# A change to a kernel

A Trainium2 kernel in raw Bass. Each change is traced through the code before it is run; then its result is given, and at the end why.

## The inputs

From the reference program:

~~~python
kernel_name = 'mk_flamingo_gated_d2_seqx_r4_20b055'
~~~

The reference program's inputs, by name, type and shape:

~~~text
x: float32 [8, 256, 512]
ctx_2048: float32 [8, 256, 512]
mask_SxS2_bc0: bool [256, 256]
mask_BxS2_bk0: bool [8, 256]
g_xattn: float32 [2]
g_ffn: float32 [2]
L0_xattn_Wq: float32 [512, 512]
L0_xattn_bq: float32 [512]
L0_xattn_Wk: float32 [128, 512]
L0_xattn_bk: float32 [128]
L0_xattn_Wv: float32 [128, 512]
L0_xattn_bv: float32 [128]
L0_xattn_Wo: float32 [512, 512]
L0_xattn_bo: float32 [512]
L0_ffn_w_fc: float32 [2048, 512]
L0_ffn_w_proj: float32 [512, 2048]
L1_xattn_Wq: float32 [512, 512]
L1_xattn_Wg: float32 [512, 512]
L1_xattn_bg: float32 [512]
L1_xattn_Wkv: float32 [1024, 512]
L1_xattn_Wo: float32 [512, 512]
L1_ffn_w12: float32 [8, 512, 512]
L1_ffn_w3: float32 [8, 512, 256]
L1_ffn_router_w: float32 [8, 512]
L1_ffn_expert_bias: float32 [8]
L1_ffn_sw1: float32 [2048, 512]
L1_ffn_sw2: float32 [2048, 512]
L1_ffn_sw3: float32 [512, 2048]
~~~

## The kernel

This version passes the check below. Parts that the changes do not touch are left out, as marked.

~~~python
from contextlib import ExitStack
import concourse.bass as bass
from concourse import mybir
F32 = mybir.dt.float32
F16 = mybir.dt.float16
U8 = mybir.dt.uint8
I32 = mybir.dt.int32
ALU = mybir.AluOpType
ACT = mybir.ActivationFunctionType
AX_X = mybir.AxisListType.X
P = 128
B, S, D = 8, 256, 512
TILES = B * S // P
# ... lines 14 to 16 left out
STK = 64
H1, HD1 = 16, 32
F0 = 2048
FS, E, FR = 2048, 8, 256
TOP = 2
NT = (B * S * TOP - E) // P + E
CH = 256
# ... lines 24 to 34 left out
def flamingo(nc, a, out, phases="ABCD"):
    with ExitStack() as ctx:
# ... lines 37 to 59 left out
        bank = [ctx.enter_context(nc.psum_tensor(f"bank{i}", [P, 512], F32)) for i in range(8)]
# ... lines 61 to 176 left out
        m8 = sb("m8", [P, 2, S], U8, stack=early)
        pad8 = sb("pad8", [B, S], U8, stack=early)
        padf = sb("padf", [B, S], stack=early)
# ... lines 180 to 226 left out
        env = dict(locals())
        phase(phase_d)
def phase_a(nc, a, env):
    sem, bank, bank16, X, ident, ident16, tg = (env[k] for k in (
        "sem", "bank", "bank16", "X", "ident", "ident16", "tg"))
    wfc, wpj, scale, raw6, raw4, cut4, m8, pad8, padf = (env[k] for k in (
        "wfc", "wpj", "scale", "raw6", "raw4", "cut4", "m8", "pad8", "padf"))
    ctx_hi, ctx_lo, x_tiles, ctx_tiles = (env[k] for k in ("ctx_hi", "ctx_lo", "x_tiles", "ctx_tiles"))
    st = ExitStack()
    def sb(name, shape, dt=F32):
        return env["sb"](name, shape, dt, stack=st)
    KV = G0 * HD0
    NEG, ONE = 3 * HD0, 3 * HD0 + 1
    wqh = sb("a_wqh", [P, KC, D], F16)
    wql = sb("a_wql", [P, KC, D], F16)
    woh = sb("a_woh", [P, KC, D], F16)
    wol = sb("a_wol", [P, KC, D], F16)
    wkvh = sb("a_wkvh", [P, KC, 2 * KV], F16)
    wkvl = sb("a_wkvl", [P, KC, 2 * KV], F16)
    XTh = sb("a_xTh", [P, KC, 2, 2 * P], F16)
    XTl = sb("a_xTl", [P, KC, 2, 2 * P], F16)
    CTh = sb("a_cTh", [P, KC, 2, 2 * P], F16)
    CTl = sb("a_cTl", [P, KC, 2, 2 * P], F16)
    NST = 3
    stage = sb("a_stage", [P, NST, D])
    tern = sb("a_tern", [P, 2, D], F16)
    fbuf = sb("a_fbuf", [P, 2, D])
    fcut = sb("a_fcut", [P, 2, 2, D], F16)
    stats = sb("a_stats", [P, 2, 6])
    mv = sb("a_mv", [P, 2, 2])
    ve = sb("a_ve", [P, 2])
    rstd = sb("a_rstd", [P, 2])
    nmean = sb("a_nmean", [P, 2])
    hold = sb("a_hold", [P, 1])
    mhalf = sb("a_mhalf", [P, 2])
    part = sb("a_part", [P, 32])
    sums = sb("a_sums", [P, 2])
    ones = sb("a_ones", [P, P])
    unround = sb("a_unround", [P, 1])
    NB = 2 * D + 2 * KV
    bias = sb("a_bias", [2, NB], F16)
    brow = sb("a_brow", [1, NB])
    blow = sb("a_blow", [1, NB], F16)
    ones2 = sb("a_ones2", [2, P], F16)
    bias_of = {"q": slice(0, D), "kv": slice(D, D + 2 * KV), "o": slice(D + 2 * KV, NB)}
    madd = sb("a_madd", [P, 2, S], F16)
    maddT = sb("a_maddT", [P, 2, S], F16)
    pad = sb("a_pad", [P, 2, B, 2])
    qs = sb("a_qs", [P, 2, H0, STK], F16)
    qT = sb("a_qT", [P, 2, H0 // 2, S], F16)
    ks = sb("a_ks", [P, 2, G0, 3, STK], F16)
    kn, kp = ks[:, :, :, 0, :], ks[:, :, :, 1, :]
    kT = sb("a_kT", [P, 2, 2 * G0, S], F16)
    VW = 2 * HD0 + 1
    vv = sb("a_v", [P, 3, 2, G0, VW], F16)
    mx = sb("a_mx", [P, 2, 2, 2, H0 // 4])
    nmx = sb("a_nmx", [P, 2, 2, H0 // 2], F16)
    nT = sb("a_nT", [H0 // 2, 2, 2 * P], F16)
    NP = 4
    prob = sb("a_prob", [P, 2, D])
    ph = sb("a_ph", [P, NP, D], F16)
    pl = sb("a_pl", [P, NP, D], F16)
    rec = sb("a_rec", [P, 2, 2, 8])
    on = sb("a_on", [P, 2, 2, D])
# ... lines 291 to 297 stand in the diff
    k_bin, k_bhi, k_blo, k_bias = (sem("k_" + n) for n in ("bias_in", "bias_hi", "bias_lo", "bias"))
    x_in = [sem(f"n_x{i}") for i in range(3)]
    c_in = [sem(f"n_c{i}") for i in range(2)]
    w_in, o_in, g_tr, g_hi, g_lo = (sem("g_" + n) for n in ("in", "wo_in", "tr", "hi", "lo"))
    o_hi, o_lo, o_tp = (sem("o_" + n) for n in ("hi", "lo", "turned"))
    n_ch, n_var, n_rstd, n_nm, n_nrm, n_half = (sem("n_" + n) for n in (
        "chain", "var", "rstd", "nmean", "normed", "half"))
    c_hi, c_lo, c_wr, x_hi, x_lo = (sem("n_" + n) for n in ("chi", "clo", "cwritten", "xhi", "xlo"))
    c_tp = [sem(f"n_cturned{i}") for i in range(2)]
    x_tp = [sem(f"n_xturned{i}") for i in range(2)]
    s_in = [sem(f"t_in{i}") for i in range(NST)]
    t_use, t_mag, t_part, t_tot, t_red, t_ch = (sem("t_" + n) for n in (
        "use", "mag", "part", "tot", "red", "chain"))
    t_tp = [sem(f"t_turned{i}") for i in range(2)]
    NS = 2 * G0 * 2
    LAG = 3
    BST, BAV, BS, BM = 0, 2, 4, 6
    PQ, PK = (10, 14), (12, 16)
    TURN0, TURN1 = 19, 0
    NEG0, NEG1 = 18, 4
    OTURN, OUT = 5, (7, 8)
    NORM = LAG + 8
    NPIECE = 32
    ROUND = 12582912.0
    SUM_AT = [1, 5, 9, 13, 17, 21, 25, 29]
    CUT_AT = [1, 6, 11, 17, 23, 28]
    LAST_AT = [1, 3, 5, 7, 9, 11, 13, 15, 17, 19, 21, 23, 25, 27]
    def which(m):
        u = m % 16
        return u // 8, 4 * (m // 16) + 2 * (u // 4 % 2) + u % 2, u // 2 % 2
    def summed(b, n):
        if b < 4 and n in SUM_AT:
            return 8 * b + SUM_AT.index(n)
    def cut_piece(b, n):
        if 4 <= b < 7 and n in CUT_AT:
            return 6 * (b - 4) + CUT_AT.index(n)
        if b == 7 and n in LAST_AT:
            return 18 + LAST_AT.index(n)
    def xt_count(f):
        return 64 * (f // 2 + f % 2)
    def ct_count(f):
        return 64 * (f // 2 + 1)
    def bodies(body):
        for b in range(B):
            body(b, b % 2, b < B - 1, b < B - 2)
    def wpiece(i):
        if i < 16:
            return a["L0_ffn_w_fc"][i * P:(i + 1) * P, :]
        r, c = (i - 16) // 4, (i - 16) % 4
        return a["L0_ffn_w_proj"][r * P:(r + 1) * P, c * D:(c + 1) * D]
    def whome(i):
        if i < 16:
            return wfc[:, i // 4, :, (i % 4) * P:(i % 4 + 1) * P]
        r, c = (i - 16) // 4, (i - 16) % 4
        return wpj[:, 4 * c:4 * c + 4, r * P:(r + 1) * P]
    with nc.Block() as block:
        @block.sync
        def _(sp):
            def load_ctx(f):
                if f == 1:
                    sp.wait_ge(c_lo, 2)
                if f >= 2:
                    sp.wait_ge(x_lo, 2 * (f - 1))
                for t in range(2):
                    sp.dma_start(fbuf[:, t, :], ctx_tiles[:, 2 * f + t, :]).then_inc(c_in[t], 16)
            def place_ctx(f):
                if f >= 2:
                    sp.wait_ge(ev["KV1"], f - 1)
                for t in range(2):
                    sp.wait_ge(c_lo, 2 * f + t + 1)
                    cols = slice(t * P, (t + 1) * P)
                    sp.dma_start_transpose(CTh[:, :, f % 2, cols], fcut[:, t, 0, :]).then_inc(c_tp[f % 2], 16)
                    sp.dma_start_transpose(CTl[:, :, f % 2, cols], fcut[:, t, 1, :]).then_inc(c_tp[f % 2], 16)
                for t in range(2):
                    rows = slice((2 * f + t) * P, (2 * f + t + 1) * P)
                    sp.dma_start(ctx_hi[rows, :], fcut[:, t, 0, :]).then_inc(c_wr, 16)
                    sp.dma_start(ctx_lo[rows, :], fcut[:, t, 1, :]).then_inc(c_wr, 16)
            def place_x(f):
                if f >= 2:
                    sp.wait_ge(ev["Q1"], f - 1)
                for t in range(2):
                    sp.wait_ge(x_lo, 2 * (f - 1) + t + 1)
                    cols = slice(t * P, (t + 1) * P)
                    sp.dma_start_transpose(XTh[:, :, f % 2, cols], fcut[:, t, 0, :]).then_inc(x_tp[f % 2], 16)
                    sp.dma_start_transpose(XTl[:, :, f % 2, cols], fcut[:, t, 1, :]).then_inc(x_tp[f % 2], 16)
            def load_piece(l):
                if l >= NST:
                    sp.wait_ge(t_use, l - NST + 1)
                sp.dma_start(stage[:, l % NST, :], wpiece(l % NPIECE)).then_inc(s_in[l % NST], 16)
            def place_maxima(b, h):
                sp.wait_ge(ev["nc"], 2 * b + h + 1)
                for half in range(2):
# ... lines 390 to 395 stand in the diff
            sp.dma_start(X[:, 0:2, :], x_tiles[:, 0:2, :]).then_inc(x_in[0], 16)
            load_ctx(0)
            sp.dma_start(raw6[:, 0:4, :], a["L0_xattn_Wq"].rearrange("(r p) c -> p r c", p=P)).then_inc(w_in, 16)
            sp.dma_start(raw6[:, 4, :], a["L0_xattn_Wk"]).then_inc(w_in, 16)
            sp.dma_start(raw6[:, 5, :], a["L0_xattn_Wv"]).then_inc(w_in, 16)
            for what, c in (("q", 0), ("k", D), ("v", D + KV), ("o", D + 2 * KV)):
                w = a["L0_xattn_b" + what].rearrange("(a n) -> a n", a=1)
                sp.dma_start(brow[:, c:c + w.shape[1]], w).then_inc(k_bin, 16)
            sp.dma_start(m8[:, :, :], a["mask_SxS2_bc0"].rearrange("(t p) k -> p t k", p=P)).then_inc(k_in, 16)
            sp.dma_start(pad8[:, :], a["mask_BxS2_bk0"]).then_inc(k_in, 16)
            sp.dma_start(X[:, 2:4, :], x_tiles[:, 2:4, :]).then_inc(x_in[1], 16)
            sp.wait_ge(k_blo, 1)
            sp.dma_start(bias[1:2, :], blow[:, :]).then_inc(k_bias, 16)
            place_ctx(0)
            load_ctx(1)
            sp.dma_start(raw4[:, :, :], a["L0_xattn_Wo"].rearrange("(r p) c -> p r c", p=P)).then_inc(o_in, 16)
            place_ctx(1)
            sp.dma_start(X[:, 4:16, :], x_tiles[:, 4:16, :]).then_inc(x_in[2], 16)
            place_x(1)
            load_ctx(2)
            for r in range(KC):
                sp.wait_ge(o_lo, r + 1)
                sp.dma_start_transpose(woh[:, :, r * P:(r + 1) * P], cut4[:, r, 0, :]).then_inc(o_tp, 16)
                sp.dma_start_transpose(wol[:, :, r * P:(r + 1) * P], cut4[:, r, 1, :]).then_inc(o_tp, 16)
            place_ctx(2)
            sp.wait_ge(g_tr, 2)
# ... lines 422 to 427 stand in the diff
            for b in range(B):
                f = b + 3
# ... lines 430 to 435 stand in the diff
                        place_ctx(f)
                    if b + 1 < B and n == NEG0 + 1:
                        place_maxima(b + 1, 0)
                    if f < B and n == 22:
                        place_x(f)
                    i = summed(b, n)
                    if i is not None:
                        load_piece(i + NST)
                    i = cut_piece(b, n)
                    if i is not None:
                        place_piece(i)
                        if NPIECE + i + NST < 2 * NPIECE:
                            load_piece(NPIECE + i + NST)
            for i in range(2):
                sp.wait_ge(t_tp[i], 16 * NPIECE // 2)
            sp.wait_ge(c_wr, 64 * B)
        @block.tensor
        def _(pe):
            pe.sem_inc(ev["AV"], 4)
            def wait(n, b, count=1, per=1):
                pe.wait_ge(ev[n], b * per + count)
            def project(dst, xh, xl, w_h, w_l, b, tt, n, what):
                x = slice(tt * P, (tt + 1) * P)
                for k in range(KC):
                    env["three"](dst, xh[:, k, b % 2, x], xl[:, k, b % 2, x], w_h[:, k, :], w_l[:, k, :], k == 0, False)
                if b == 0:
                    pe.wait_ge(k_bhi, 1)
                    pe.wait_ge(k_bias, 16)
                nc.tensor.matmul(dst, ones2[:, :], bias[:, bias_of[what]], start=False, stop=True).then_inc(ev[n], 1)
            def q_of(b, tt):
                if tt:
# ... lines 467 to 473 stand in the diff
                    wait("x0", b - 3)
                project(bank[BM][:, :], XTh, XTl, wqh, wql, b, tt, f"Q{tt}", "q")
            def kv_of(b, tt):
                if tt:
                    wait("lv0", b)
                else:
                    pe.wait_ge(c_tp[b % 2], ct_count(b))
                    if b:
                        wait("ck", b - 1, 4, 4)
                    if b >= 3:
                        wait("x1", b - 3)
                project(bank[BM + 1][:, 0:2 * KV], CTh, CTl, wkvh, wkvl, b, tt, f"KV{tt}", "kv")
            def turn_q(b, tt, h):
                if h == 0 and tt == 0:
                    wait("lq0", b)
                    wait("lq1", b)
                    if b:
                        wait("nc", b - 1, 1, 2)
                else:
                    wait("cq", b, 2 * h + tt, 4)
                for j in range(8):
                    c = qs[:, tt, 16 * h + 2 * j:16 * h + 2 * j + 2, :].rearrange("p h c -> p (h c)")
                    last = nc.tensor.transpose(bank16(BM)[:, j * P:(j + 1) * P], c, ident16[:, :])
                last.then_inc(ev["tq"], 1)
            def turn_k(b, tt, h):
                if h == 0 and tt == 0:
                    wait("lk0", b)
                    wait("lk1", b)
                    wait("lv1", b)
                else:
                    wait("ck", b, 2 * h + tt, 4)
                for j in range(8):
                    c = ks[:, tt, 4 * h + j // 2, 1 - j % 2:3 - j % 2, :].rearrange("p d c -> p (d c)")
                    last = nc.tensor.transpose(bank16(BM + 1)[:, j * P:(j + 1) * P], c, ident16[:, :])
                last.then_inc(ev["tk"], 1)
            def scores(b, par, m):
                tt, g, half = which(m)
                bk = bank[BS + m % 2]
# ... lines 512 to 518 stand in the diff
                for r in range(2):
                    last = nc.tensor.matmul(bk[:, r * S:(r + 1) * S], qT[:, par, 2 * g + r, tt * P:(tt + 1) * P],
                                            kT[:, par, 2 * g + half, :], start=False, stop=True,
                                            skip_group_check=True)
                last.then_inc(ev["S"], 1)
            def turn_maxima(b, h):
                wait("nm", b, h + 1, 2)
                for tt in range(2):
                    last = nc.tensor.transpose(bank16(BM)[0:H0 // 2, tt * P:(tt + 1) * P], nmx[:, h, tt, :], ident16[:, :])
                last.then_inc(ev["nt"], 1)
            def turned_scores(b, par, n):
                g, half, kc = n // 4, n // 2 % 2, n % 2
                bk = bank[BST + n % 2]
                wait("E", b, n + 1, NS)
                if n % 16 == 0:
                    wait(f"ng{n // 16}", b, 32, 32)
                if half == 0:
                    nc.tensor.matmul(bk[:, :].rearrange("p (r k) -> p r k", r=2), ident16[:, :],
                                     maddT[:, kc, :].unsqueeze(1).broadcast_to([P, 2, S]), start=True, stop=True)
                nc.tensor.matmul(bk[:, :], kT[:, par, 2 * g + half, kc * P:(kc + 1) * P],
                                 qT[:, par, 2 * g:2 * g + 2, :].rearrange("p r q -> p (r q)"),
                                 start=False, stop=True, skip_group_check=True).then_inc(ev["ST"], 1)
            def times_v(b, n):
                g, half, kc = n // 4, n // 2 % 2, n % 2
                if n % 8 == 0:
                    wait("ON", b, g // 2 + 1, G0 // 2)
                wait("L", b, n + 3, NS)
                into = bank[BAV + g // 2 % 2]
                for r in range(2):
                    for qt in range(2):
                        c = (((qt * 2 + g % 2) * 2 + r) * 2 + half) * (HD0 + 1)
                        q = slice((2 * r + qt) * P, (2 * r + qt + 1) * P)
                        first = n % 8 == 0 and r == 0 and qt == 0
                        nc.tensor.matmul(into[:, c:c + HD0 + 1], ph[:, n % NP, q], vv[:, b % 3, kc, g, 0:HD0 + 1],
                                         start=first, stop=False, skip_group_check=True)
                        nc.tensor.matmul(into[:, c:c + HD0], ph[:, n % NP, q], vv[:, b % 3, kc, g, HD0 + 1:VW],
                                         start=False, stop=False, skip_group_check=True)
                        last = nc.tensor.matmul(into[:, c:c + HD0 + 1], pl[:, n % NP, q], vv[:, b % 3, kc, g, 0:HD0 + 1],
                                                start=False, stop=(kc == 1), skip_group_check=True)
                last.then_inc(ev["AV"], 1)
            def turn_output(b):
                wait("ON", b, G0 // 2 + 2, G0 // 2)
                for tt in range(2):
                    for k in range(KC):
                        last = nc.tensor.transpose(bank[BM + tt][:, k * P:(k + 1) * P], on[:, b % 2, tt, k * P:(k + 1) * P],
                                                   ident[:, :])
                    last.then_inc(ev[f"To{tt}"], 1)
            def output(b, tt):
                if b == 0 and tt == 0:
                    pe.wait_ge(o_tp, 16 * 2 * KC)
                wait(f"lO{tt}", b)
                for k in range(KC):
                    env["three"](bank[BM + tt][:, :], oTh[:, tt, k, :], oTl[:, tt, k, :], woh[:, k, :], wol[:, k, :],
                                 k == 0, False)
                nc.tensor.matmul(bank[BM + tt][:, :], ones2[:, :], bias[:, bias_of["o"]], start=False,
                                 stop=True).then_inc(ev[f"O{tt}"], 1)
            for t in range(2):
                pe.wait_ge(n_nrm, t + 1)
                for k in range(KC):
                    last = nc.tensor.transpose(bank[t][:, k * P:(k + 1) * P], stage[:, t, k * P:(k + 1) * P], ident[:, :])
                last.then_inc(g_tr, 1)
            pe.wait_ge(w_in, 48)
            for k in range(KC):
                for r in range(4):
                    last = nc.tensor.transpose(bank[2 + k][:, r * P:(r + 1) * P], raw6[:, r, k * P:(k + 1) * P], ident[:, :])
                last.then_inc(g_tr, 1)
            for h in range(2):
                for k in range(2):
                    for r in range(2):
                        c = (2 * k + r) * P
                        last = nc.tensor.transpose(bank[6 + h][:, c:c + P], raw6[:, 4 + r, (2 * h + k) * P:(2 * h + k + 1) * P],
                                                   ident[:, :])
                last.then_inc(g_tr, 1)
            pe.wait_ge(g_lo, 8)
            q_of(0, 0)
            pe.wait_ge(k_pad, 1)
            for t in range(2):
                last = nc.tensor.transpose(bank[0][:, t * B:(t + 1) * B], padf[:, t * P:(t + 1) * P], ident[0:B, 0:B])
            last.then_inc(k_tr, 1)
            pe.wait_ge(k_m, 1)
            for k in range(2):
                for t in range(2):
                    last = nc.tensor.transpose(bank16(1)[:, k * S + t * P:k * S + (t + 1) * P],
                                               madd[:, t, k * P:(k + 1) * P], ident16[:, :])
            last.then_inc(k_tr, 1)
            kv_of(0, 0)
            q_of(0, 1)
            kv_of(0, 1)
            for h in range(2):
                for tt in range(2):
                    turn_q(0, tt, h)
                    turn_k(0, tt, h)
            for m in range(NS):
                if m in (2, 10):
                    q_of(1, m // 8)
                if m in (6, 14):
                    kv_of(1, m // 8)
# ... lines 616 to 627 stand in the diff
                if b == 4:
                    wait("ck", b + 1, 2, 4)
                    pe.wait_ge(t_part, 1)
                    nc.tensor.matmul(bank[BM + 1][:, 0:2], ones[:, :], sums[:, :], start=True,
                                     stop=True).then_inc(t_tot, 1)
                for n in range(NS):
                    if n == 0:
                        wait("lv0", b)
                        wait("lv1", b)
                    turned_scores(b, par, n)
                    if n >= LAG:
                        times_v(b, n - LAG)
                    elif b:
# ... lines 641 to 657 stand in the diff
                            wait("ck", b + 1, 4, 4)
                        wait("nc", b, 2, 2)
                        if b >= 2:
                            wait("x1", b - 2)
                        turn_output(b - 1)
                    if b and n in OUT:
                        output(b - 1, OUT.index(n))
                    if more and n == NEG0:
                        if more2:
                            wait("lq1", b + 2)
                        elif b:
                            wait("x0", b - 1)
                        turn_maxima(b + 1, 0)
                    if not more2:
                        continue
                    for tt in range(2):
                        if n == PQ[tt]:
# ... lines 675 to 682 stand in the diff
            for n in range(NS - LAG, NS):
                times_v(B - 1, n)
            turn_output(B - 1)
            for tt in range(2):
                output(B - 1, tt)
        @block.scalar
        def _(act):
            act.sem_inc(ev["E"], 2)
            def wait(n, b, count=1, per=1):
# ... lines 692 to 699 stand in the diff
                  .then_inc(ev[f"hq{tt}"], 1)
            def high_kv(b, tt):
                wait(f"KV{tt}", b)
                if b:
                    wait("tk", b - 1, tt + 3, 4)
                k4 = bank[BM + 1][:, 0:KV].rearrange("p (g c) -> p g c", g=G0).unsqueeze(2).broadcast_to([P, G0, 2, HD0])
                p4, n4 = (t[:, tt, :, 0:3 * HD0].rearrange("p g (r c) -> p g r c", r=3)[:, :, 0:3:2, :] for t in (kp, kn))
                nc.scalar.activation(vv[:, b % 3, tt, :, 0:HD0], bank[BM + 1][:, KV:2 * KV].rearrange("p (g c) -> p g c", g=G0),
                                     ACT.Copy).then_inc(ev[f"hv{tt}"], 1)
                if b == 0:
                    act.wait_ge(k_ch, 2)
                nc.scalar.activation(ks[:, tt, :, 0:2, ONE], pad[:, tt, b:b + 1, :].broadcast_to([P, G0, 2]), ACT.Copy)
                nc.scalar.activation(p4, k4, ACT.Copy)
                nc.scalar.activation(n4, k4, ACT.Copy, scale=-1.0).then_inc(ev[f"hk{tt}"], 1)
            def take_maxima(b, h):
                wait("nt", b, h + 1, 2)
                if b:
                    act.wait_ge(ev[f"ng{h}"], 32 * b)
                nc.scalar.activation(nT[:, h, :], bank16(BM)[0:H0 // 2, 0:2 * P], ACT.Copy).then_inc(ev["nc"], 1)
            def high_output(b):
                for tt in range(2):
                    wait(f"To{tt}", b)
                    nc.scalar.activation(oTh[:, tt], bank[BM + tt][:, :].rearrange("p (k c) -> p k c", k=KC), ACT.Copy)\
                      .then_inc(ev[f"hO{tt}"], 1)
            def normal(f, t):
                act.wait_ge(n_nm, f + 1)
                if f:
                    act.wait_ge(c_lo, 2 * f + 2)
                dst = fbuf[:, t, :] if f else stage[:, t, :]
                nc.scalar.activation(dst, X[:, 2 * f + t, :], ACT.Identity, bias=nmean[:, t:t + 1],
                                     scale=rstd[:, t:t + 1]).then_inc(n_nrm, 1)
            def absolute(i):
                act.wait_ge(s_in[i % NST], 16 * (i // NST) + 16)
                if i >= 2:
                    act.wait_ge(t_use, i - 1)
                nc.scalar.activation(tern[:, i % 2, :], stage[:, i % NST, :], ACT.Abs,
                                     accum_out=part[:, i:i + 1]).then_inc(t_use, 1)
            def sign(i):
                act.wait_ge(t_mag, i + 1)
                if i >= 2:
                    act.wait_ge(t_tp[i % 2], 16 * (i // 2))
                else:
                    act.wait_ge(t_use, NPIECE - 1 + i)
                nc.scalar.activation(tern[:, i % 2, :], stage[:, (NPIECE + i) % NST, :], ACT.Sign,
                                     bias=unround[:, 0:1]).then_inc(t_use, 1)
            act.wait_ge(k_bin, 64)
            nc.scalar.activation(bias[0:1, :], brow[:, :], ACT.Copy).then_inc(k_bhi, 1)
            normal(0, 0)
            normal(0, 1)
            for g in range(8):
                act.wait_ge(g_tr, g + 1)
                if g < 2:
                    dst, src = XTh[:, :, 0, g * P:(g + 1) * P], bank[g][:, :].rearrange("p (k c) -> p k c", k=KC)
                elif g < 6:
                    dst, src = wqh[:, g - 2, :], bank[g][:, :]
                else:
                    dst, src = wkvh[:, 2 * (g - 6):2 * (g - 6) + 2, :], bank[g][:, :].rearrange("p (k c) -> p k c", k=2)
                nc.scalar.activation(dst, src, ACT.Copy).then_inc(g_hi, 1)
            for tt in range(2):
                high_q(0, tt)
                high_kv(0, tt)
            normal(1, 0)
            normal(1, 1)
            for tt in range(2):
# ... lines 764 to 769 left out
            def body(b, par, more, more2):
                for n in range(NS):
                    wait("ST", b, n + 1, NS)
                    act.wait_ge(ev["AV"], b * NS + n + 1)
                    wait("L", b, n + 1, NS)
# ... lines 775 to 784 left out
                    if more and n == NEG0:
# ... lines 786 to 798 left out
        def _(pool):
# ... lines 800 to 807 left out
            def ctx_high(f, t):
# ... lines 809 to 811 left out
                elif f:
# ... lines 813 to 853 left out
            def body(b, par, more, more2):
                for n in range(NS):
                    pool.wait_ge(ev["E"], b * NS + n + 3)
# ... lines 857 to 866 left out
        def _(dve):
            for n, credit in (("ON", 2), ("M", 2)):
                dve.sem_inc(ev[n], credit)
            def wait(n, b, count=1, per=1):
                dve.wait_ge(ev[n], b * per + count)
# ... lines 872 to 903 left out
            def low_q(b, tt):
                wait(f"hq{tt}", b)
                nc.vector.scalar_tensor_tensor(out=qs[:, tt, :, 2 * HD0:3 * HD0],
                                               in0=bank[BM][:, :].rearrange("p (h c) -> p h c", h=H0), scalar=HD0 ** -0.5,
                                               in1=qs[:, tt, :, 0:HD0], op0=ALU.mult, op1=ALU.subtract)\
                  .then_inc(ev[f"lq{tt}"], 1)
# ... lines 910 to 919 left out
            def take(b, tt, h, what):
                dst, src, n, c = (qT, BM, "tq", "cq") if what == "q" else (kT, BM + 1, "tk", "ck")
                wait(n, b, 2 * h + tt + 1, 4)
                nc.vector.tensor_copy(dst[:, b % 2, 8 * h:8 * h + 8, tt * P:(tt + 1) * P],
                                      bank16(src).rearrange("p (j q) -> p j q", j=8)).then_inc(ev[c], 1)
            def maxima(b, m):
                tt, g, half = which(m)
                h = m // 16
                wait("S", b, m + 1, NS)
                nc.vector.tensor_reduce(mx[:, h, tt, half, 2 * (g % 4):2 * (g % 4) + 2],
                                        bank[BS + m % 2][:, :].rearrange("p (r k) -> p r k", r=2), AX_X, ALU.max)\
                  .then_inc(ev["M"], 1)
                if m % 16 == 15:
                    wait("M", b, m + 3, NS)
                    if b:
                        wait("nt", b - 1, h + 1, 2)
                    nc.vector.tensor_scalar(nmx[:, h, :, :].rearrange("p t e -> p (t e)"),
                                            mx[:, h].rearrange("p t e j -> p (t e j)"), -1.0, None, ALU.mult)\
                      .then_inc(ev["nm"], 1)
            def normalise(link, b, p):
                wait("AV", b, 8 * p + 8 + NP, NS)
# ... lines 941 to 945 left out
                nc.vector.tensor_tensor(on[:, b % 2, :, p * P:(p + 1) * P].rearrange("p t (h c) -> p t h c", h=8),
                                        o[:, :, :, 0:HD0],
                                        rec[:, p % 2].unsqueeze(3).broadcast_to([P, 2, 8, HD0]), ALU.mult)\
                  .then_inc(ev["ON"], 1)
            def low_output(b):
                for tt in range(2):
                    wait(f"hO{tt}", b)
                    nc.vector.tensor_tensor(oTl[:, tt], bank[BM + tt][:, :].rearrange("p (k c) -> p k c", k=KC),
                                            oTh[:, tt], ALU.subtract).then_inc(ev[f"lO{tt}"], 1)
            def residual(b):
                for tt in range(2):
                    wait(f"O{tt}", b)
                    nc.vector.scalar_tensor_tensor(out=X[:, 2 * b + tt, :], in0=bank[BM + tt][:, :], scalar=tg[:, 0:1],
                                                   in1=X[:, 2 * b + tt, :], op0=ALU.mult, op1=ALU.add)\
                      .then_inc(ev[f"x{tt}"], 1)
            klink = Chain(dve, k_ch)
            nc.vector.memset(qs[:, :, :, :], 0.0)
            nc.vector.memset(ks[:, :, :, :, :], 0.0)
            klink(nc.vector.memset(mx[:, :, :, :, :], 0.0))
            nc.vector.memset(qs[:, :, :, ONE:ONE + 1], 1.0)
            nc.vector.memset(kp[:, :, :, NEG:NEG + 1], 1.0)
            nc.vector.memset(kn[:, :, :, NEG:NEG + 1], -1.0)
            nc.vector.memset(vv[:, :, :, :, HD0:HD0 + 1], 1.0)
            moments(0)
            mean(0)
            nc.vector.memset(ones2[:, :], 1.0)
            dve.wait_ge(k_bhi, 1)
            nc.vector.tensor_tensor(blow[:, :], brow[:, :], bias[0:1, :], ALU.subtract).then_inc(k_blo, 1)
            for g in range(8):
                dve.wait_ge(g_hi, g + 1)
                if g < 2:
                    cols = slice(g * P, (g + 1) * P)
                    dst, hi, src = XTl[:, :, 0, cols], XTh[:, :, 0, cols], bank[g][:, :].rearrange("p (k c) -> p k c", k=KC)
                elif g < 6:
                    dst, hi, src = wql[:, g - 2, :], wqh[:, g - 2, :], bank[g][:, :]
                else:
                    k = slice(2 * (g - 6), 2 * (g - 6) + 2)
                    dst, hi, src = wkvl[:, k, :], wkvh[:, k, :], bank[g][:, :].rearrange("p (k c) -> p k c", k=2)
                nc.vector.tensor_tensor(dst, src, hi, ALU.subtract).then_inc(g_lo, 1)
            dve.wait_ge(k_in, 32)
            nc.vector.tensor_scalar(padf[:, :], pad8[:, :], MASKED, None, ALU.mult).then_inc(k_pad, 1)
            nc.vector.tensor_scalar(madd[:, :, :], m8[:, :, :], MASKED, None, ALU.mult).then_inc(k_m, 1)
            dve.wait_ge(k_tr, 1)
            nc.vector.tensor_scalar(pad[:, :, :, 0], bank[0][:, 0:2 * B].rearrange("p (t b) -> p t b", t=2), -1.0, None,
                                    ALU.mult)
            klink(nc.vector.tensor_copy(pad[:, :, :, 1], bank[0][:, 0:2 * B].rearrange("p (t b) -> p t b", t=2)))
            dve.wait_ge(k_tr, 2)
            klink(nc.vector.tensor_copy(maddT[:, :, :], bank16(1)[:, 0:2 * S].rearrange("p (t q) -> p t q", t=2)))
            moments(1)
            mean(1)
            for tt in range(2):
                low_q(0, tt)
                low_kv(0, tt)
            for h in range(2):
                for tt in range(2):
                    take(0, tt, h, "q")
                    take(0, tt, h, "k")
            for m in range(NS):
                if m == 4:
                    moments(2)
                if m == 8:
                    mean(2)
                if m in (4, 12):
# ... lines 1009 to 1016 stand in the diff
            def body(b, par, more, more2):
                link = Chain(dve, ev["ch"], b * PER)
                if b == 4:
                    scales()
                for n in range(NS):
                    if b and n == 3:
                        normalise(old[0], b - 1, G0 // 2 - 1)
                    if n >= NORM and (n - NORM) % 8 == 0:
                        normalise(link, b, (n - NORM) // 8)
                    if b and n == OTURN + 1:
                        low_output(b - 1)
                    if b and n == OUT[1] + 1:
                        residual(b - 1)
                    if b + 3 < B and n == 4:
                        moments(b + 3)
                    if b + 3 < B and n == 8:
                        mean(b + 3)
                    if cut_piece(b, n) is not None:
# ... lines 1035 to 1042 stand in the diff
                        if n == PQ[tt] + 1:
# ... lines 1044 to 1051 stand in the diff
                    nc.vector.reduce_sum(sums[:, :], part[:, :].rearrange("p (m u) -> p m u", m=2), AX_X).then_inc(t_part, 1)
            old = [None]
            bodies(body)
            normalise(old[0], B - 1, G0 // 2 - 1)
            low_output(B - 1)
            residual(B - 1)
    st.close()
def phase_b(nc, a, env):
    sem, bank, X, ident, tg = (env[k] for k in ("sem", "bank", "X", "ident", "tg"))
    wfc, wpj, scale, fx, fcut, cwh, cwl = (env[k] for k in ("wfc", "wpj", "scale", "fx", "fcut", "cwh", "cwl"))
    xch, xcl, CTh, CTl, c_ct, ctx_hi, ctx_lo = (env[k] for k in ("xch", "xcl", "CTh", "CTl", "c_ct", "ctx_hi", "ctx_lo"))
    st = ExitStack()
    def sb(name, shape, dt=F32):
        return env["sb"](name, shape, dt, stack=st)
    NH = F0 // D
    HC = F0 // P
    LEAD = 4
    XTh = sb("b_xTh", [P, KC, LEAD * P], F16)
    XTl = sb("b_xTl", [P, KC, LEAD * P], F16)
    fstats = sb("b_fstats", [P, LEAD, 6])
    fmv = sb("b_fmv", [P, LEAD, 2])
    fve = sb("b_fve", [P, LEAD, 2])
    frs = sb("b_frs", [P, LEAD, 2, 2])
    fq = sb("b_fq", [P, LEAD, 3])
    h32 = sb("b_h", [P, 2, F0])
    hcut = sb("b_hcut", [P, 2, 2, F0], F16)
    hTh = sb("b_hTh", [P, 2, HC, P], F16)
    hTl = sb("b_hTl", [P, 2, HC, P], F16)
    stats = sb("b_stats", [P, 2, NH, 6])
    mv = sb("b_mv", [P, 2, 2])
    ve = sb("b_ve", [P, 2])
    rs = sb("b_rs", [P, 2, 2])
    hq = sb("b_hq", [P, 2, 3])
    mhalf = sb("b_mh", [P, 1])
    NG, RG = 5 * KC, 3
    craw = sb("b_craw", [P, RG, 4, P])
    wkv = a["L1_xattn_Wkv"]
    cw = [a["L1_xattn_Wq"], a["L1_xattn_Wg"], wkv[0:D, :], wkv[D:2 * D, :], a["L1_xattn_Wo"]]
    ORDER = [2, 3, 0, 1, 4]
    w_in = [sem(f"w_in{i}") for i in range(RG)]
    w_tr, w_hi, w_lo = (sem("w_" + n) for n in ("tr", "hi", "lo"))
    def group(g):
        return ORDER[g // KC], g % KC
    hold = sb("b_hold", [P, 1])
    b_mh, b_ch, f_var, f_rs, f_nm, f_xn, f_cl, f_hi, f_lo = (sem("bf_" + n) for n in (
        "half", "chain", "var", "rstd", "nmean", "normed", "clipped", "hi", "lo"))
    f_tp = [sem(f"bf_turned{i}") for i in range(LEAD)]
    b_up, b_ge, b_var, b_rs, b_nm, b_xn, b_cl, b_hi, b_lo, b_dn, b_out = (sem("b_" + n) for n in (
        "up", "gelu", "var", "rstd", "nmean", "normed", "clipped", "hi", "lo", "down", "out"))
    b_tp = [sem(f"b_turned{i}") for i in range(2)]
    UP, ACC = 0, 4
    WITHIN = (128.0 - 1e-6) / 128.0
    CNEXT = 13
    with nc.Block() as block:
        @block.sync
        def _(sp):
            def load_weight(g):
                if g >= RG:
                    sp.wait_ge(w_tr, g - RG + 1)
                w, k = group(g)
                sp.dma_start(craw[:, g % RG], cw[w][:, k * P:(k + 1) * P].rearrange("(r p) c -> p r c", p=P))\
                  .then_inc(w_in[g % RG], 16)
            def place_front(f):
                sp.wait_ge(f_lo, f + 1)
# ... lines 1116 to 1420 left out
def phase_c(nc, a, env):
    sem, bank, X, ident, tg = (env[k] for k in ("sem", "bank", "X", "ident", "tg"))
# ... lines 1423 to 1451 left out
    ev = {n: sem("c_" + n) for n in names}
# ... lines 1453 to 1459 left out
    with nc.Block() as block:
# ... lines 1461 to 1530 left out
        def _(pe):
            pe.wait_ge(c_one, 1)
            def wait(n, b):
                pe.wait_ge(ev[n], b + 1)
# ... lines 1535 to 1550 left out
            for b in range(B):
# ... lines 1552 to 1586 left out
                for tt in range(2):
                    wait(f"lG{tt}", b)
                    for c in range(KC):
                        qT = qq[:, c // 2, (c % 2) * 2 * P + tt * P:(c % 2) * 2 * P + (tt + 1) * P]
                        dst = bank[2 + tt][:, c * AW:(c + 1) * AW] if c < 3 else bank[6 + tt][:, 0:AW]
                        last = nc.tensor.matmul(dst, qT, kv[:, c, :], start=True, stop=True)
# ... lines 1593 to 1627 left out
            def wait(n, b):
                dve.wait_ge(ev[n], b + 1)
# ... lines 1630 to 1701 left out
def phase_d(nc, a, env):
    sem, bank, X, ident, tg, three = (env[k] for k in ("sem", "bank", "X", "ident", "tg", "three"))
# ... lines 1704 to 1709 left out
    NS = FS // CH
# ... lines 1711 to 1713 left out
    LAST = NS - 1
# ... lines 1715 to 1752 left out
    before = sb("r_before", [P, TILES, E], F32, rst)
# ... lines 1754 to 1808 left out
    for c in range(2, NS):
# ... lines 1810 to 1848 left out
        for tt in range(TPB):
# ... lines 1850 to 1871 left out
        for tt in range(TPB):
# ... lines 1873 to 1883 left out
    with nc.Block() as block:
# ... lines 1885 to 1961 left out
        def _(pe):
# ... lines 1963 to 2033 left out
            for s in range(NS * SPC):
# ... lines 2035 to 2046 left out
                elif s % SPC == 0 and s:
# ... lines 2048 to 2065 left out
            pe_down(pe, NS * SPC - 1)
        @block.scalar
        def _(act):
# ... lines 2069 to 2087 left out
            for s in range(NS * SPC):
# ... lines 2089 to 2107 left out
        def _(dve):
# ... lines 2109 to 2220 left out
            for s in range(NS * SPC):
# ... lines 2222 to 2229 left out
                elif s and s % JC == 0 and s != LAST * SPC:
# ... lines 2231 to 2268 left out
            finish(NS * BPC - 1)
# ... lines 2270 to 2275 left out
def kernel(**inputs):
# ... lines 2277 to 2286 left out
    out = nc.dram_tensor("out_x", (B, S, D), F32, kind="ExternalOutput").ap()
# ... lines 2288 to 2290 left out
~~~

## The check

Each version is built for the chip and then run in the instruction-level simulator with its race detector on. The run must end, and the outputs must be finite and agree with the reference within bounds. A version can fail by a data race, a semaphore race, a deadlock, NaN or inf, wrong values, a read of memory that it has not written, or a refusal by the build. The simulator fills memory that was never written with NaN and refuses most reads of bytes that still belong to an earlier tile.

## Change 1, to the kernel above

~~~diff
--- before.py
+++ after.py
@@ -291,7 +291,7 @@
     oTh = sb("a_oTh", [P, 2, KC, P], F16)
     oTl = sb("a_oTl", [P, 2, KC, P], F16)
     names = ("Q0", "Q1", "KV0", "KV1", "hq0", "hq1", "lq0", "lq1", "hk0", "hk1",
-             "lk0", "lk1", "hv0", "hv1", "lv0", "lv1", "tq", "tk", "cq", "ck", "S", "M", "nm",
+             "lk0", "lk1", "hv0", "hv1", "lv0", "lv1", "tq", "tq0", "tq1", "tk", "cq", "ck", "S", "M", "nm",
              "nt", "nc", "ng0", "ng1", "ST", "E", "L", "AV", "ON", "To0", "To1", "hO0", "hO1", "lO0", "lO1", "O0", "O1", "x0", "x1", "ch")
     ev = {n: sem("a_" + n) for n in names}
     k_in, k_ch, k_pad, k_tr, k_m = (sem("k_" + n) for n in ("in", "chain", "pad", "tr", "mask"))
@@ -390,6 +390,16 @@
                     r = 4 * HD0 * half + NEG
                     sp.dma_start(qT[r:r + 1, b % 2, 8 * h:8 * h + 8, :], nT[8 * half:8 * half + 8, h, :])\
                       .then_inc(ev[f"ng{h}"], 16)
+            def place_q(b, h):
+                if b >= 2:
+                    sp.wait_ge(ev["ST"], NS * (b - 2) + 16 * (h + 1))
+                for tt in range(2):
+                    sp.wait_ge(ev[f"lq{tt}"], b + 1)
+                    for u in range(2):
+                        p0 = 8 * h + 4 * u
+                        sp.dma_start_transpose(qT[:, b % 2, p0:p0 + 4, tt * P:(tt + 1) * P],
+                                               qs[:, tt, 2 * p0:2 * p0 + 8, :].rearrange("p h c -> p (h c)"))\
+                          .then_inc(ev[f"tq{h}"], 16)
             def place_piece(i):
                 sp.wait_ge(t_use, NPIECE + i + 1)
                 sp.dma_start_transpose(whome(i), tern[:, i % 2, :]).then_inc(t_tp[i % 2], 16)
@@ -422,6 +432,7 @@
             for l in range(NST):
                 load_piece(l)
             sp.wait_ge(o_tp, 16 * 2 * KC)
+            place_q(1, 0)
             place_maxima(0, 0)
             place_x(2)
             place_maxima(0, 1)
@@ -430,6 +441,10 @@
                 if f < B:
                     load_ctx(f)
                 for n in range(NS):
+                    if b + 1 < B and n == 0:
+                        place_q(b + 1, 1)
+                    if b + 2 < B and n == TURN0 + 1:
+                        place_q(b + 2, 0)
                     if b and n == NEG1 + 1:
                         place_maxima(b, 1)
                     if f < B and n == 10:
@@ -467,7 +482,7 @@
                     wait("lq0", b)
                 elif b:
                     pe.wait_ge(x_tp[b % 2], xt_count(b))
-                    wait("cq", b - 1, 4, 4)
+                    pe.wait_ge(ev["cq"], 4)
                 if tt == 0 and b >= 2:
                     wait("nc", b - 2, 2, 2)
                 if tt == 0 and b >= 3:
@@ -512,7 +527,10 @@
                 wait("M", b, m + 1, NS)
                 if m % 16 == 0:
                     wait("ck", b, 2 + m // 8, 4)
-                    wait("cq", b, 2 + m // 8, 4)
+                    if b:
+                        pe.wait_ge(ev[f"tq{m // 16}"], 64 * b)
+                    else:
+                        pe.wait_ge(ev["cq"], 2 + m // 8)
                 if half == 0:
                     nc.tensor.matmul(bk[:, :].rearrange("p (r k) -> p r k", r=2), ident16[:, :],
                                      madd[:, tt, :].unsqueeze(1).broadcast_to([P, 2, S]), start=True, stop=True)
@@ -616,12 +634,10 @@
                 if m == 18:
                     wait("lq1", 1)
                     turn_maxima(0, 0)
-                if m in (20, 24):
-                    turn_q(1, (m - 20) // 4, 0)
                 if m in (22, 26):
                     turn_k(1, (m - 22) // 4, 0)
                 scores(0, 0, m)
-            wait("cq", 1, 2, 4)
+            wait("nc", 0, 1)
             turn_maxima(0, 1)
             pe.wait_ge(k_ch, 3)
             def body(b, par, more, more2):
@@ -641,17 +657,13 @@
                         times_v(b - 1, NS + n - LAG)
                     if more:
                         scores(b + 1, 1 - par, n)
-                        if n in (TURN1, TURN1 + 2):
-                            if b == 0 and n == TURN1:
-                                wait("nc", 0, 2, 2)
-                            turn_q(b + 1, (n - TURN1) // 2, 1)
                         if n in (TURN1 + 1, TURN1 + 3):
                             if b == 4 and n == TURN1 + 1:
                                 pe.wait_ge(t_red, 1)
                             turn_k(b + 1, (n - TURN1) // 2, 1)
                     if b and n == NEG1:
-                        if more:
-                            wait("cq", b + 1, 4, 4)
+                        if b >= 2:
+                            wait("x0", b - 2)
                         turn_maxima(b, 1)
                     if b and n == OTURN:
                         if more:
@@ -675,8 +687,6 @@
                             q_of(b + 2, tt)
                         if n == PK[tt]:
                             kv_of(b + 2, tt)
-                        if n == TURN0 + 2 * tt:
-                            turn_q(b + 2, tt, 0)
                         if n == TURN0 + 2 * tt + 1:
                             turn_k(b + 2, tt, 0)
             bodies(body)
@@ -692,8 +702,11 @@
                 act.wait_ge(ev[n], b * per + count)
             def high_q(b, tt):
                 wait(f"Q{tt}", b)
-                if b:
-                    wait("tq", b - 1, tt + 3, 4)
+                if b >= 2:
+                    act.wait_ge(ev["tq0"], 64 * (b - 1))
+                    act.wait_ge(ev["tq1"], 64 * (b - 1))
+                elif b:
+                    wait("tq", 0, tt + 3)
                 nc.scalar.activation(qs[:, tt, :, 0:2 * HD0].rearrange("p h (r c) -> p h r c", r=2),
                                      bank[BM][:, :].rearrange("p (h c) -> p h c", h=H0).unsqueeze(2)
                                      .broadcast_to([P, H0, 2, HD0]), ACT.Copy, scale=HD0 ** -0.5)\
@@ -1009,8 +1022,6 @@
                     low_q(1, m // 8)
                 if m in (8, 16):
                     low_kv(1, m // 8 - 1)
-                if m in (21, 25):
-                    take(1, (m - 21) // 4, 0, "q")
                 if m in (23, 27):
                     take(1, (m - 23) // 4, 0, "k")
                 maxima(0, m)
@@ -1035,8 +1046,8 @@
                         magnitude(cut_piece(b, n))
                     if more:
                         maxima(b + 1, n)
-                        if TURN1 <= n < TURN1 + 4:
-                            take(b + 1, (n - TURN1) // 2, 1, "qk"[(n - TURN1) % 2])
+                        if n in (TURN1 + 1, TURN1 + 3):
+                            take(b + 1, (n - TURN1) // 2, 1, "k")
                     if not more2:
                         continue
                     for tt in range(2):
@@ -1044,8 +1055,8 @@
                             low_q(b + 2, tt)
                         if n == PK[tt] + 1:
                             low_kv(b + 2, tt)
-                    if TURN0 <= n < TURN0 + 4:
-                        take(b + 2, (n - TURN0) // 2, 0, "qk"[(n - TURN0) % 2])
+                    if n in (TURN0 + 1, TURN0 + 3):
+                        take(b + 2, (n - TURN0) // 2, 0, "k")
                 old[0] = link
                 if b == 3:
                     dve.wait_ge(t_use, NPIECE)
~~~

### Trace

1. Hunks in order.
- `names`: adds semaphores `tq0`, `tq1`.
- SP: new `place_q(b, h)`, DMA transposes `qs` into `qT`, +16 each on `tq{h}`; waits `ST`, `lq0`, `lq1`.
- SP prologue: `place_q(1, 0)` after the `o_tp` wait. SP loop: `place_q(b+1, 1)` at n=0, `place_q(b+2, 0)` at n=20.
- PE `q_of`: `cq` wait becomes a constant 4. `scores`: batches ≥1 wait `tq0`/`tq1` at 64b.
- PE warm-up and body: `turn_q` removed for batches ≥1; before `turn_maxima(0, 1)`, `cq` becomes `nc` ≥ 1; before `turn_maxima(b, 1)`, `cq` becomes `x0`.
- ACT `high_q`: waits `tq0`, `tq1`. DVE: `take(..., "q")` removed for batches ≥1, k takes kept.

2. Shapes. Constants for HD0 and H0 are left out, but `NEG + 2 <= STK=64` and the 8-transposes-per-half loop with `16 * h + 2 * j` fit H0=32, HD0=16, G0=8, NS=32. `qs` is [128, 2, 32, 64], `qT` [128, 2, 16, 256]. For h=1, u=1: p0=12, source heads 24..31, 8×64=512 contiguous columns; destination pairs 12..15, [128, 4, 128]. This is the form of `CTh[:, :, f % 2, cols]` from `fcut[:, t, 0, :]`, also [128, 4, 128] from [128, 512].

3. Contents. Chunk j of the source is heads 2(p0+j) and the next, so qT[c, p0+j, q] = qs[q, 128j+c] within the slice, as `turn_q` followed by `take` gave. F16, 128 partitions, offsets of multiples of 256 bytes, SBUF destination, SP queue: within the Trainium skill's DMA engine page limits for a DMA transpose. That page also warns that transposes from two streams corrupt each other; every printed transpose DMA is issued from SP, one stream. Closed.

4. Is `qs` complete when the DMA reads it? `sp.wait_ge(ev[f"lq{tt}"], b + 1)`: `low_q` waits `hq{tt}` and increments `lq{tt}` once per batch, so b+1 covers batch b. The zero NEG and one ONE columns come from memsets ahead of it on DVE's strict FIFO; nothing printed rewrites them. Row NEG of `qT` thus starts as zero for the first scores.

5. Can `high_q` overwrite `qs` early? For b=1: `wait("tq", 0, tt + 3)` gives 3 and 4; `tq` now ends at 4 after h0t0, h0t1, h1t0, h1t1, so h=1 of that tt has been turned. For b=2: `tq0` and `tq1` ≥ 64, and each `place_q` posts 2×2×16=64, so all of batch 1's reads have landed. For b=7: 384 = 6 batches. Closed by those two waits.

6. Can two batches mix on `tq0`? `place_q(b+1, 0)` waits `lq0` ≥ b+2, which needs `high_q(b+1)`, which waits `tq0` and `tq1` ≥ 64b. Batch 1 is the first user. No increment of a later batch can fill an earlier wait, and every wait is for the full 64b. No semaphore race.

7. Can `place_q` overwrite `qT` still in use? b=1 uses slot 1, untouched before. b=2, h=0: `ST` ≥ 16, so `turned_scores(0, 0..15)` are complete; those use g 0..3, pairs 0..7, exactly h=0. b=2, h=1: `ST` ≥ 32, pairs 8..15. b=7: 32·5+16 and 32·6, covering batch 5 in the same slot. Scores of batch b−2 precede these on PE, and matmuls complete in program order. The maxima rows written by `place_maxima(b-2, h)` landed before, since `turned_scores` waits `ng{h}`. Closed.

8. Can the transpose overwrite the maxima row afterwards? `place_maxima(b, h)` waits `nc` ≥ 2b+h+1, which follows `nt`, `nm`, all 16 maxima of that half, their `S`, and scores that waited `tq{h}` ≥ 64b. Ordered through completions, without relying on queue order. Closed.

9. Do scores read complete `qT`? m=0 uses pairs 0..7 and waits `tq0` ≥ 64b; m=16 uses 8..15 and waits `tq1`. Batch 0: `cq` ≥ 2 and 4, from the untouched four takes. For q_of(1,0), `cq` ≥ 4 equals the old value; for later batches it is already met, so bank 6 must be protected otherwise.

10. Bank 6 (BM). `q_of(b, 0)` follows `turn_maxima(b-2, 1)` and possibly `output(b-3, 0)`: it waits `nc` ≥ 2(b−2)+2 and `x0` for b−3. `q_of(b, 1)` waits `lq0`. `turn_maxima(b+1, 0)` at n=18 waits `lq1` of b+2, or `x0` of b−1 in body 6. `turn_output(b-1)` waits `nc` ≥ 2b+2. What orders `turn_maxima(b, 1)` after ACT has read `turn_maxima(b, 0)`, now that the `cq` wait is gone? For b=0, `wait("nc", 0, 1)` does. For b ≥ 1, PE already passed `turned_scores(b, 0)` at n=0, which waits `ng0` ≥ 32b+32; that DMA was issued after SP waited `nc` ≥ 2b+1. Hence the read is done before n=4. Closed by that chain.

11. The new `wait("x0", b - 2)`: in body b=2, x0 ≥ 1; residual(0) is at DVE body 1, n=9. Body 7 asks x0 ≥ 6 from residual(5) in body 6. Satisfiable. The removed `nc` wait at b=0, n=TURN1 guarded only `turn_q(1, 0, 1)`; the next bank 6 writer is `q_of(2, 0)`, which waits `nc` ≥ 2.

12. Remaining takes: TURN1 n=1, 3 give tt 0, 1; TURN0 n=20, 22 give tt 0, 1; they match `turn_k` on PE at 1, 3 and 20, 22. `ck` and `tk` counts are unchanged, so bank 7 keeps its guards.

13. Does SP block in a cycle? Prologue: `place_q(1, 0)` needs `low_q(1, 1)` at DVE m=12; PE reaches that without `tq0`. Then `place_maxima(0, 0)` and `(0, 1)` need maxima of batch 0 only, which need no new SP work. Body 0, n=0: `place_q(1, 1)` needs nothing new; PE needs `tq1` only at n=16, ACT for `high_q(2, 0)` after Q0 at n=10.

14. Middle body b=3: at n=0 SP waits `ST` ≥ 96, the end of body 2, which needs no later SP instruction. The preceding `load_ctx(6)` asks x_lo ≥ 10, already demanded by `place_x(5)`. At n=20, `place_q(5, 0)` waits `ST` ≥ 112 and lq ≥ 6, produced at DVE n=11 and 15. PE then needs `tq0` at body 4, n=0. SP's weight-piece waits before n=20 concern steps at n ≤ 17. Last calls: `place_q(7, 0)` in body 5, `place_q(7, 1)` in body 6. The piece and pool bodies are partly left out, but the new waits point only backwards in n. No cycle appears.

15. Build. Two semaphores are added; the total cannot be formed since other phases' lists are left out. No SBUF is added. All names used (`TURN0`, `ST`, `qs`, `qT`) exist when the function runs.

16. Weighing: no fault found. The riskiest new access is the DMA write of `qT` over the slot of batch b−2, closed by `sp.wait_ge(ev["ST"], NS * (b - 2) + 16 * (h + 1))`; the bank 6 reuse by `turn_maxima(b, 1)` is closed by the `ng0` wait. The residual doubts are the semaphore total and left-out lines. The forecast is a pass.

Verdict before the run: it passes the check (chance of passing: 86 in 100).

### Result

The version passed the check. It also gave the right result on a Trainium2 chip.

## Why change 1 passed

A near version failed with a data race:

~~~text
PsumBankConflict: PSUM bank conflict (core 0): PE WRITE(bank6) and the earlier Activation READ(bank6) both use PSUM bank 6, partitions 0-31, and nothing orders them: the earlier instruction is Activation instruction #35 and engine PE is only synchronized with Activation instructions through #34.
Prior Instruction I-6890 : ACT Activation wait:S[a_nt]>=1 out=[dt.float16@a_nT_set:[[512, 16], [1, 256]]] in=[dt.float16@bank6_set:[[1024, 16], [1, 256]], 0, 1, 0] func=ActivationFunctionType.Copy  update:S[a_nc]++1
[cut]
~~~

From that version to this one:

~~~diff
--- before.py
+++ after.py
@@ -638,4 +638,5 @@
                     turn_k(1, (m - 22) // 4, 0)
                 scores(0, 0, m)
+            wait("nc", 0, 1)
             turn_maxima(0, 1)
             pe.wait_ge(k_ch, 3)
~~~

One place where it can break is PSUM bank 6 in the warm-up. `turn_maxima(0, 0)` writes `bank16(BM)`, and ACT's `take_maxima(0, 0)` reads it and then increments `nc`. `turn_maxima(0, 1)` writes the same bank again, and its own wait, `wait("nm", b, h + 1, 2)`, follows DVE's maxima. For batch 0 those never wait on ACT's read.

Before the change `turn_q(1, 0, 0)` stood between the two and carried `wait("nc", b - 1, 1, 2)`, that is `nc` ≥ 1. `wait("cq", 1, 2, 4)` then covered the reads of the turned q. Deleting `turn_q` for batch 1 removes that order, and the added `wait("nc", 0, 1)` restores it.

The near version lacks only that line. Its message shows an ACT read of bank 6 that waits `S[a_nt]>=1`, writes `a_nT` and updates `a_nc`, so it is `take_maxima(0, 0)`. The PE write is not named, but in the printed code the next PE write of bank 6 after `turn_maxima(0, 0)` is `turn_maxima(0, 1)`, and the added wait stands directly before it. The rule comes from the message, and the Trainium skill's PSUM page agrees: two engines on one bank and quadrant must be ordered.

For later batches, `turned_scores(b, par, 0)` waits `ng0` ≥ 32b+32, which follows `nc` ≥ 2b+1.

The trace in hindsight. The forecast was right. Step 10 decided it: it asked what orders `turn_maxima(b, 1)` after ACT's read, gave `wait("nc", 0, 1)` for b=0 and the `ng0` chain for b ≥ 1. The near run confirms the b=0 half. Steps 1 to 15 hold. Step 16 sums up too shortly: it says that the bank 6 reuse by `turn_maxima(b, 1)` is closed by the `ng0` wait, which is so only for b ≥ 1, since `turn_maxima(0, 1)` comes before the first `turned_scores`; for b=0 only `wait("nc", 0, 1)` closes it, as step 10 says.

Step 2 inferred H0=32; the message's 16 partitions of `a_nT`, declared with H0 // 2, bear it out. Steps 3 and 14 leaned on left-out Pool and ACT lines, and step 15 left the semaphore total open. The pass settles the build, the semaphore total and the absence of a hang in the simulator; the right result on the chip speaks for the transposes there. Step 16 ranked the `qT` overwrite first, with bank 6 second.

To carry over. When a change moves an operation off an engine and deletes its instructions, list the waits those instructions carried and check, for the first batch separately, whether a later writer of the same PSUM bank relied on them.
